# A change to a kernel

A Trainium2 kernel in raw Bass. Each change is traced through the code before it is run; then its result is given, and at the end why.

## The inputs

From the reference program:

~~~python
kernel_name = 'mk_xattn_ffn_d4_seqx_r8_77b4ba'
~~~

The reference program's inputs, by name, type and shape:

~~~text
x: float32 [16, 64, 512]
ctx_4096: float32 [16, 64, 512]
mask_1x1xSxS2_ff0: float32 [1, 1, 64, 64]
L0_xattn_Wq: float32 [64, 64]
L0_xattn_bq: float32 [64]
L0_xattn_Wk: float32 [64, 64]
L0_xattn_bk: float32 [64]
L0_xattn_Wv: float32 [64, 64]
L0_xattn_bv: float32 [64]
L0_xattn_Wo: float32 [64, 64]
L0_xattn_bo: float32 [64]
L0_ffn_A: float32 [8, 16, 512]
L0_ffn_B: float32 [8, 512, 16]
L0_ffn_Wr: float32 [8, 512]
L0_ffn_br: float32 [8]
L1_xattn_Wq: float32 [1536, 512]
L1_xattn_Wk: float32 [384, 512]
L1_xattn_Wv: float32 [384, 512]
L1_xattn_Wo: float32 [512, 1536]
L1_ffn_A: float32 [4, 16, 512]
L1_ffn_B: float32 [4, 512, 16]
L1_ffn_Wr: float32 [4, 512]
L2_xattn_q_proj_w: float32 [4096, 512]
L2_xattn_k_proj_w: float32 [1024, 512]
L2_xattn_v_proj_w: float32 [1024, 512]
L2_xattn_o_proj_w: float32 [512, 4096]
L2_xattn_q_norm_w: float32 [128]
L2_xattn_k_norm_w: float32 [128]
L2_ffn_W_base: float32 [512, 512]
L2_ffn_b_base: float32 [512]
L2_ffn_W_router: float32 [8, 512]
L2_ffn_b_router: float32 [8]
L2_ffn_lora_A: float32 [8, 512, 16]
L2_ffn_lora_B: float32 [8, 16, 512]
L3_xattn_Wq: float32 [512, 4096]
L3_xattn_Wk: float32 [512, 1024]
L3_xattn_Wv: float32 [512, 1024]
L3_xattn_Wo: float32 [4096, 512]
L3_xattn_q_norm_w: float32 [128]
L3_xattn_k_norm_w: float32 [128]
L3_ffn_weight_packed: int32 [4096, 32]
L3_ffn_weight_scales: float32 [4096]
L3_ffn_weight_zeros: float32 [4096]
L3_ffn_bias: float32 [512]
~~~

## The kernel

This version passes the check below. Parts that the changes do not touch are left out, as marked.

~~~python
from contextlib import ExitStack
import numpy as np
import concourse.bass as bass
from concourse import mybir
ALU = mybir.AluOpType
ACT = mybir.ActivationFunctionType
AX = mybir.AxisListType
F32 = mybir.dt.float32
F32R = mybir.dt.float32r
I32 = mybir.dt.int32
P = 128
D = 512
KD = D // P
B, S = 16, 64
T = B * S // P
HG = 4
NB = 2
W0 = 16
H0 = 8
PAD0 = W0 // 2
KW = D + W0
# ... lines 22 to 31 left out
        self.scale = float(d) ** -0.5
        self.steps = groups * T
        self.end = n0 + self.steps
        self.cols = HG * d + 2 * d
# ... lines 36 to 39 left out
class Experts:
    def __init__(self, experts, rank, dense, slot, c0):
        self.e, self.r, self.dense, self.slot, self.c0 = experts, rank, dense, slot, c0
        self.er = experts * rank
        self.cols = self.er + experts
def build(nc, a):
# ... lines 46 to 57 stand in the diff
        def at(name, shape, dt, offset):
            n = int(np.prod(shape[1:])) * 4
            return nc.alloc_sbuf_tensor_at(name, shape, dt, offset=offset), offset + (n + 31) // 32 * 32
        base = (used + 31) // 32 * 32
        X, o = at("x", [P, T, D], F32, base)
        HT_at = o
# ... lines 64 to 70 stand in the diff
            if s == 0:
                wo0_at = o
            wo_at = o
            WOh[s], o = at(f"wo_hi{s}", [P, HG, D], F32R, o)
            WOl[s], o = at(f"wo_lo{s}", [P, HG, D], F32R, o)
# ... lines 76 to 79 left out
        ident, o = at("ident", [P, P], F32, o)
        ident_r, o = at("ident_r", [P, P], F32R, o)
# ... lines 82 to 85 left out
        st, o = at("ln_stats", [P, T, 6], F32, o)
# ... lines 87 to 101 left out
        work = o
# ... lines 103 to 109 left out
        qT, o = at("qT", [P, HG * P], F32, o)
        kT, o = at("kT", [P, 2 * P], F32, o)
# ... lines 112 to 133 left out
        pair, o = at("pairs", [P, T, 8, 8], F32, o)
        pair2, o = at("pairs2", [P, T, 4, 4], F32, o)
        gates, o = at("gates", [P, T, 8], F32, o)
        assert o <= nc.sbuf_usable_end
        packed, o = at("packed", [P, 4, 256], I32, wo_at)
        low4, o = at("low4", [P, 4, 256], I32, o)
        wdq, o = at("w_dequant", [P, 4, 8, 32, 2], F32, o)
# ... lines 141 to 187 stand in the diff
        sems = {}
        def sem(name):
            if name not in sems:
                sems[name] = ctx.enter_context(nc.semaphore(name))
            return sems[name]
# ... lines 193 to 199 left out
        def prime(eng, who):
            for name in STEP[who]:
                eng.sem_inc(sem(name), START)
        def tile_of(H, k, t, s):
# ... lines 204 to 209 stand in the diff
            return ps["qT"] if t == 0 else ps[("y", "oT", "kT")[(t - 1) % 3]]
        def norm_bank(phase, t):
            if phase % 2:
                return ps[("q", "kv")[t % 2]]
            return ps[("s", "pT", "qT", "kT", "s", "pT", "s", "pT")[t]]
        @block.sync
        def _(sp):
            sp.dma_start(w0[:, :, :], a["w0"]).then_inc(sem("w0_in"), 16)
            sp.dma_start(b0[:, :], a["b0"]).then_inc(sem("b0_in"), 16)
            for h in range(T // 2):
# ... lines 220 to 226 stand in the diff
            sp.dma_start(knorm[:, :], a["knorm"]).then_inc(sem("small_in"), 16)
            sp.dma_start(rb[0][:, :], a["f0_rb"].partition_broadcast(P)).then_inc(sem("small_in"), 16)
            sp.dma_start(rb[1][:, :], a["f2_rb"].partition_broadcast(P)).then_inc(sem("small_in"), 16)
            sp.dma_start(tri[:, :], a["tri"].partition_broadcast(P)).then_inc(sem("small_in"), 16)
            sp.dma_start(bias[:, :], a["f2_bias"].partition_broadcast(P)).then_inc(sem("small_in"), 16)
            sp.dma_start(wsc[:, :, :], a["scales"].rearrange("(t p) g -> p t g", p=P)).then_inc(sem("small_in"), 16)
            sp.dma_start(wze[:, :, :], a["zeros"].rearrange("(t p) g -> p t g", p=P)).then_inc(sem("small_in"), 16)
            def load(c, k, src):
# ... lines 235 to 237 left out
                sp.dma_start(stage[c % 2][0:rows, 0:n], src).then_inc(sem(f"stage{c % 2}"), 16)
# ... lines 239 to 241 left out
            def load_group(l, g, name):
                for c in range(KD):
                    load(c, l.c0 + g * CHUNKS + c, a[name + "_qkv"][bass.ds(g, 1), c].rearrange("o p n -> (o p) n"))
                for c in range(2):
                    load(c, l.c0 + g * CHUNKS + KD + c,
# ... lines 247 to 258 stand in the diff
            load_experts(F1, a["f1_ar"])
            sp.wait_ge(sem("x_add"), L1.end)
            sp.dma_start(Bf[0:F1.er, :], a["f1_b"]).then_inc(sem("ff_in"), 16)
# ... lines 262 to 264 left out
            sp.wait_ge(sem("x_add"), L2.end)
            sp.dma_start(Bf[:, :], a["f2_b"]).then_inc(sem("ff_in"), 16)
# ... lines 267 to 269 left out
            sp.dma_start(bias[:, :], a["f3_bias"].partition_broadcast(P)).then_inc(sem("bias_in"), 16)
            sp.wait_ge(sem("y_mm"), L3.end - T)
            sp.dma_start(packed[:, :, :], a["packed"].rearrange("(t p) c -> p t c", p=P)).then_inc(sem("pk_in"), 16)
            for t in range(T):
                sp.wait_ge(sem("dense_add"), T + t + 1)
                sp.dma_start(a["out"][t * P:(t + 1) * P, :], X[:, t, :]).then_inc(sem("out"), 16)
            sp.wait_ge(sem("out"), 16 * T)
        @block.tensor
# ... lines 278 to 286 stand in the diff
                    pe.matmul(out, sh, mh, start=(k == 0), stop=False)
                    pe.matmul(out, sh, ml, start=False, stop=False)
                    last = pe.matmul(out, sl, mh, start=False, stop=(k == n - 1))
                return last
            def norm_T(phase, t):
# ... lines 292 to 296 left out
                for k in range(KD):
                    last = pe.transpose(bank[:, k * P:(k + 1) * P], xn[t % 2][:, k * P:(k + 1) * P], ident[:, :])
                last.then_inc(sem("ln_T"), 1)
            def windowed_attention():
                banks = ("q", "kv", "s", "qT", "kT", "pT")
                pe.wait_ge(sem("w0_in"), 16)
                for m in range(3 * T):
# ... lines 304 to 308 left out
                            pe.wait_ge(sem("v_ev"), (m - 6) // 2 + 1)
# ... lines 310 to 316 left out
                    pe.matmul(ps[banks[m % 6]][:, :], w0[:, j, :], moving, start=True, stop=True).then_inc(sem("l0_mm"), 1)
                def head_sums(w, h, m):
                    pe.wait_ge(sem("prod"), w * (T // 2) + (m + 1))
                    if m == 0:
                        pe.wait_ge(sem("dots_ev"), w + 1)
                    for e in range(2):
                        t = 2 * m + e
                        c = 32 * (t % 4)
# ... lines 325 to 401 stand in the diff
                wk = wdq[:, :, :, :, :].rearrange("p t g j e -> p t (g j e)")
                for o_ in range(4):
                    last = pe.transpose(bank[:, o_ * P:(o_ + 1) * P], wk[:, o_, k * P:(k + 1) * P], ident[:, :])
                last.then_inc(sem("wdq_T"), 1)
            def experts(f, phase, index, x_done, part=None):
                xf = index * T
                if f is None:
                    wh, wl, cols, n_dense = WQh[1], WQl[1], 0, T
                else:
                    wh, wl, cols, n_dense = WQh[f.slot], WQl[f.slot], f.cols, 0
# ... lines 412 to 431 left out
                def gates_T(h):
                    pe.wait_ge(sem("gated"), 2 * index + h + 1)
                    for j in range(4):
                        last = pe.transpose(ps[("qT", "kT")[h]][0:f.er, j * P:j * P + P],
# ... lines 436 to 488 left out
            def attention(l, phase, fill):
# ... lines 490 to 531 left out
                def transpose_p(n):
# ... lines 533 to 540 left out
                    else:
                        for hp in range(2):
                            last = pe.transpose(ps["pT"][:, hp * P:(hp + 1) * P], sc[:, hp * P:(hp + 1) * P],
                                                ident[:, :])
                    last.then_inc(sem("pT_mm"), 1)
                def values(n, v):
# ... lines 547 to 549 left out
                    if l.tiles == 2:
                        for b in range(NB):
                            c = slice(b * 2 * P, (b + 1) * 2 * P)
                            last = passes(ps["oT"][0:d, c], [(vh[v][:, b * d:(b + 1) * d], vl[v][:, b * d:(b + 1) * d],
                                                              pTh[:, c], pTl[:, c])])
                    else:
                        last = passes(ps["oT"][0:d, :], [(vh[v][:, 0:d], vl[v][:, 0:d], pTh[:, :], pTl[:, :])])
# ... lines 557 to 621 left out
                                fill[1]()
                project_out(l.end - 1, T - 1, slots[1], 0, spare=6)
# ... lines 624 to 629 stand in the diff
            attention(L1, 2, ahead(F1, 3, 1, L1.end))
            experts(F1, 3, 1, L1.end)
            attention(L2, 4, ahead(F2, 5, 2, L2.end))
            experts(F2, 5, 2, L2.end)
            attention(L3, 6, ahead(None, 7, 3, L3.end))
            experts(None, 7, 3, L3.end)
        @block.scalar
# ... lines 637 to 643 stand in the diff
            def copy(out, in_):
                return act.activation(out, in_, ACT.Copy)
            def cut_hi(c, k, out, rows, n, src_view=None):
# ... lines 647 to 650 left out
                copy(out, src).then_inc(sem("w_hi"), 1)
            def cut_experts(f, only=None):
                n = f.cols + (D if f.dense else 0)
                for c in range(KD) if only is None else (only,):
                    cut_hi(c, f.c0 + c, WQh[f.slot][:, c, 0:n], P, n)
# ... lines 656 to 663 left out
            def norm_x(phase, t):
# ... lines 665 to 667 left out
                act.activation(xn[t % 2][:, :], X[:, t, :], ACT.Identity, bias=shift[:, t:t + 1],
                               scale=rstd[:, t:t + 1]).then_inc(sem("ln_xn"), 1)
# ... lines 670 to 673 left out
            def windowed_attention():
                act.wait_ge(sem("b0_in"), 16)
                for m in range(3 * T):
# ... lines 677 to 679 left out
                        continue
                    dst = (q0[:, t, :], K0[:, t, PAD0:PAD0 + D])[j]
# ... lines 682 to 722 stand in the diff
                    act.wait_ge(sem("lr_mm"), index * T + max(t, 1) + 1)
                    copy(lr[:, t, 0:f.cols], lr_bank(t, f.cols)).then_inc(sem("lr_ev"), 1)
                def gate_exp(h):
                    if index < 2:
                        act.wait_ge(sem("gate_in"), 2 * index + h + 1)
# ... lines 728 to 732 left out
                         ps[("qT", "kT")[h]][0:f.er, :]).then_inc(sem("gT_ev"), 1)
# ... lines 734 to 766 left out
                copy(WQh[1][:, k, 0:D], ps[("qT", "kT", "s", "pT")[k]][:, :]).then_inc(sem("wdq_hi"), 1)
            def attention(l, f, phase):
                d = l.d
                def v_and_squares(n, v):
                    act.wait_ge(sem("kv_mm"), n + 1)
                    act.wait_ge(sem("av_mm"), n - 3)
                    kv = ps["kv"][:, 0:l.tiles * 2 * d].rearrange("p (j c) -> p j c", j=l.tiles)
# ... lines 774 to 786 left out
                         ps["qT"][0:d, :].rearrange("p (h b q) -> p h b q", h=HG, b=NB)).then_inc(sem("qT_ev"), 1)
                def exps(n):
                    act.wait_ge(sem("ssub"), n + 1)
                    act.activation(sc[:, 0:4 * l.keys], sc[:, 0:4 * l.keys], ACT.Exp,
                                   scale=1.0 if l.masked else l.scale).then_inc(sem("exp"), 1)
                def pT_out(n):
# ... lines 793 to 795 left out
                        copy(pTh[:, :], ps["pT"][:, :]).then_inc(sem("pT_hi"), 1)
                    else:
                        for b in range(NB):
                            last = copy(pTh[b * S:(b + 1) * S, b * 2 * P:(b + 1) * 2 * P],
# ... lines 800 to 805 left out
                def oT_out(n):
# ... lines 807 to 809 left out
                        copy(by_head(oTh), from_batch(ps["oT"])).then_inc(sem("oT_hi"), 1)
                        return
                    copy(by_head(oTh)[:, :, 0:3], from_batch(ps["oT"])[:, :, 0:3])
                    for c in range(3):
                        last = copy(oTh[d:P, c * P:(c + 1) * P].rearrange("p (b q) -> p b q", b=NB), tail_of(c))
# ... lines 815 to 885 left out
            def cut_ctx(c):
                act.wait_ge(sem("ctxT_in"), 16)
                copy(HTh[:, c, :, :, 0], ctxT[:, c, :].rearrange("p (b j) -> p b j", b=B)).then_inc(sem("ctx_hi"), 1)
            windowed_attention()
            norm_x(1, 0)
            norm_x(1, 1)
            for t in range(4):
# ... lines 893 to 899 stand in the diff
            experts(F0, 1, cuts)
# ... lines 901 to 912 left out
                    norm_x(7, t + 2)
# ... lines 914 to 920 stand in the diff
                return pool.tensor_tensor(out, in0, in1, ALU.subtract)
            def cut_lo(c, k, out, hi, rows, n, src_view=None):
# ... lines 923 to 926 left out
                sub(out, src, hi.bitcast(F32)).then_inc(sem("w_lo"), 1)
            def cut_experts(f, chunks=range(KD)):
                n = f.cols + (D if f.dense else 0)
                for c in chunks:
                    cut_lo(c, f.c0 + c, WQl[f.slot][:, c, 0:n], WQh[f.slot][:, c, 0:n], P, n)
# ... lines 932 to 987 left out
            def add_bias(phase, tiles):
                for t in tiles:
                    pool.wait_ge(sem("ln_xn"), phase * T + t + 1)
# ... lines 991 to 1018 stand in the diff
                sub(HTl[:, c, :, :, 0], ctxT[:, c, :].rearrange("p (b j) -> p b j", b=B),
                    HTh[:, c, :, :, 0].bitcast(F32)).then_inc(sem("ctx_lo"), 1)
# ... lines 1021 to 1046 left out
            pool.wait_ge(sem("bias_in"), 16)
            add_bias(7, range(T))
# ... lines 1049 to 1057 stand in the diff
                ins.then_inc(sem("dve_link"), 1)
                dve.wait_ge(sem("dve_link"), links[0])
            def sub(out, in0, in1):
                return dve.tensor_tensor(out, in0, in1, ALU.subtract)
            def stats(t):
                dve.bn_stats(st[:, t, :], X[:, t, :]).then_inc(sem("ln_st"), 1)
            def mean_var(phase, h):
                for t in range(4 * h, 4 * h + 4):
                    dve.wait_ge(sem("ln_st"), phase * T + t + 1)
                    dve.bn_aggr(mv[:, t, :], st[:, t, :]).then_inc(sem("ln_mv"), 1)
# ... lines 1068 to 1071 left out
            def windowed_attention():
                for pad in (K0, V0):
                    dve.memset(pad[:, :, 0:PAD0], 0.0)
                    dve.memset(pad[:, :, PAD0 + D:KW], 0.0).then_inc(sem("pads"), 1)
                dve.memset(mx0[:, :], -3.0e38).then_inc(sem("max_l0"), 1)
# ... lines 1077 to 1080 left out
                                      b0[:, 2:3], None, ALU.add).then_inc(sem("v_ev"), 1)
# ... lines 1082 to 1105 left out
                dve.wait_ge(sem("pads"), 2)
                dve.wait_ge(sem("l0_ev"), 2 * T)
# ... lines 1108 to 1114 stand in the diff
                    dve.tensor_tensor(pair_of[m][:, :, :], q0[:, tt, :], K0[:, tt, bass.ds(w, D)],
                                      ALU.mult).then_inc(sem("prod"), 1)
# ... lines 1117 to 1123 left out
                            if m == 0:
                                running_max(i * 2 + (h - 2))
# ... lines 1126 to 1192 stand in the diff
                dve.wait_ge(sem("lr_ev"), index * T + 4 * h + 4)
                if index == 0:
                    dve.wait_ge(sem("small_in"), SMALL)
                logits = lr[:, tt, f.er:f.er + e]
                over_e = lambda v: v[:, tt].unsqueeze(2).to_broadcast([P, 4, e])
                zv, ev, wv, gv = z[:, tt, 0:e], z2[:, tt, 0:e], z3[:, tt, 0:e], gates[:, tt, 0:e]
                pv, qv = pair[:, tt, 0:e, 0:e], pair2[:, tt, :, :]
# ... lines 1200 to 1250 left out
            def experts(f, phase):
                index = (phase - 1) // 2
                dense = (lambda *tiles: dense_add(0, tiles)) if f.dense else (lambda *tiles: None)
                def x_update(t):
                    dve.wait_ge(sem("ff_mm"), index * T + t + 1)
                    dve.tensor_tensor(X[:, t, :], X[:, t, :], ps[("oT", "y", "q", "kv")[t % 4]][:, :], ALU.add)\
                        .then_inc(sem("x_ff"), 1)
# ... lines 1258 to 1301 left out
                    kv = ps["kv"][:, 0:l.tiles * 2 * d].rearrange("p (j c) -> p j c", j=l.tiles)
# ... lines 1303 to 1320 left out
                    kv = ps["kv"][:, 0:l.tiles * 2 * d].rearrange("p (j c) -> p j c", j=l.tiles)[:, :, 0:d]
# ... lines 1322 to 1336 left out
                    src = ps["kT"][0:d, 0:l.tiles * P]
# ... lines 1338 to 1367 left out
                        sub(pTl[:, :], ps["pT"][:, :], pTh[:, :].bitcast(F32)).then_inc(sem("pT_lo"), 1)
# ... lines 1369 to 1379 left out
                        sub(by_head(oTl), from_batch(ps["oT"]), by_head(oTh).bitcast(F32)).then_inc(sem("oT_lo"), 1)
# ... lines 1381 to 1388 left out
                def x_update(n, t):
                    dve.wait_ge(sem("y_mm"), n + 1)
                    dve.tensor_tensor(X[:, t, :], X[:, t, :], ps["y"][:, :], ALU.add).then_inc(sem("x_add"), 1)
# ... lines 1392 to 1506 left out
def kernel(**inputs):
# ... lines 1508 to 1511 left out
    def pair_rows(w):
        out = np.zeros((P, P), w.dtype)
        out[:S, :S] = w.T
        out[S:, S:] = w.T
        return out
# ... lines 1517 to 1521 left out
    def group_out(wo, groups, d):
        w = wo.reshape(groups, HG, d, D)
        if HG * d == 3 * P:
            w = np.concatenate([w[:, 0:3], w[:, 3].reshape(groups, 3, P - d, D)], 2)
        return np.ascontiguousarray(w.transpose(0, 2, 1, 3).reshape(groups, P, -1))
    def rows(w):
        return np.ascontiguousarray(w.T.reshape(KD, P, -1))
# ... lines 1529 to 1538 stand in the diff
        "ctxT": np.ascontiguousarray(v["ctx_4096"].reshape(B * S, D).T.reshape(KD, P, B * S)),
        "mask": v["mask_1x1xSxS2_ff0"].reshape(S, S),
# ... lines 1541 to 1549 stand in the diff
        "f0_b": np.ascontiguousarray(v["L0_ffn_B"].transpose(0, 2, 1).reshape(P, D)),
        "f0_rb": v["L0_ffn_br"],
        "f1_ar": rows(np.concatenate([ranks(v["L1_ffn_A"]), v["L1_ffn_Wr"]], 0)),
        "f1_b": np.ascontiguousarray(v["L1_ffn_B"].transpose(0, 2, 1).reshape(64, D)),
# ... lines 1554 to 1579 left out
~~~

## The check

Each version is built for the chip and then run in the instruction-level simulator with its race detector on. The run must end, and the outputs must be finite and agree with the reference within bounds. A version can fail by a data race, a semaphore race, a deadlock, NaN or inf, wrong values, a read of memory that it has not written, or a refusal by the build. The simulator fills memory that was never written with NaN and refuses most reads of bytes that still belong to an earlier tile.

## Change 1, to the kernel above

~~~diff
--- before.py
+++ after.py
@@ -46,12 +46,26 @@
     L1 = Attention(4, 96, 2, None, False, 1, START, 4)
     L2 = Attention(8, 128, 1, 1e-5, True, 0, L1.end, L1.c0 + CHUNKS * 4 + 4)
     L3 = Attention(8, 128, 2, 1e-6, False, 1, L2.end, L2.c0 + CHUNKS * 8 + 4)
-    F0 = Experts(8, 16, False, 0, 0)
+    F0 = Experts(8, 16, False, 2, 0)
     F1 = Experts(4, 16, False, 1, L1.c0 + CHUNKS * 4)
     F2 = Experts(8, 16, True, 0, L2.c0 + CHUNKS * 8)
     SMALL = 16 * 10
-    SUMS = 6
-    SUM_AT = (7, 9, 13, 15, 16 + 1, 16 + 5)
+    HD = S // H0
+    RING = 6
+    steps0 = [(p, w) for p in range(2) for w in range(W0)]
+    direct = lambda p, w: w >= W0 - 2 or (p == 0 and w < 2)
+    added = []
+    pair_no, released = {}, []
+    for j, (p, w) in enumerate(steps0):
+        if direct(p, w) or w % 2 == 0:
+            added.append(j)
+        if not direct(p, w) and w % 2 == 0:
+            pair_no[j] = len(pair_no)
+    for j, (p, w) in enumerate(steps0):
+        if j in added:
+            released.append(("acc_mm", 4 * added.index(j) + 4))
+        else:
+            released.append(("pair", pair_no[j - 1] + 1))
     NORM0 = L1.steps
     with ExitStack() as ctx:
         used = nc.sbuf_usable_end - nc.sbuf_bytes_remaining
@@ -64,7 +78,7 @@
         HTh, o_e = at("hT_hi", [P, KD, B, S, 2], F32R, o)
         HTl, o = at("hT_lo", [P, KD, B, S, 2], F32R, o_e)
         w_at = o
-        WQh = [None, None]; WQl = [None, None]; WOh = [None, None]; WOl = [None, None]
+        WQh = [None] * 3; WQl = [None] * 3; WOh = [None, None]; WOl = [None, None]
         for s in range(2):
             WQh[s], o = at(f"wqkv_hi{s}", [P, KD, QC], F32R, o)
             WQl[s], o = at(f"wqkv_lo{s}", [P, KD, QC], F32R, o)
@@ -141,47 +155,36 @@
         assert o <= w_end
         wsc, o = at("w_scales", [P, 4, 8], F32, bias_at)
         wze, o = at("w_zeros", [P, 4, 8], F32, o)
-        dots, o = at("dots", [P, W0 + 1, D], F32, w_at)
-        ctxn, _ = at("ctxn", [P, T, D], F32, w_at)
+        WQh[2], o = at("f0_hi", [P, KD, F0.cols], F32R, w_at)
+        WQl[2], o = at("f0_lo", [P, KD, F0.cols], F32R, o)
+        ctxn, _ = at("ctxn", [P, T, D], F32, o)
+        o_bh, o = at("o_by_head", [P, HD, D], F32, o)
+        assert o <= wo0_at
+        ctxT, o = at("ctxT", [P, KD, B * S], F32, wo0_at)
+        v0_at = o
+        V0, o = at("v_padded", [P, T, KW], F32, o)
+        o_l0, _ = at("o_l0", [P, T, D], F32, o)
         K0, o = at("k_padded", [P, T, KW], F32, o)
-        V0, o = at("v_padded", [P, T, KW], F32, o)
         E0, o = at("head_sum", [P, 2, 32], F32, o)
-        ETr, o = at("head_spread", [P, T, P], F32R, o)
         w0, o = at("w_l0", [P, 4, P], F32, o)
         b0, o = at("b_l0", [P, 4], F32, o)
         assert o <= w_end
+        dots, o = at("dots", [P, W0, D], F32, HT_at)
+        Vb, o = at("v_by_head", [P, HD, KW], F32, o)
+        pairs_at = [o, o + 4 * 2 * D]
+        assert o + 2 * 4 * 2 * D <= w_at
         q0, o = at("q_l0", [P, T, D], F32, work)
-        mx0, o = at("max_l0", [P, D], F32, o)
-        rspread = [None, None]
-        spread_of = [None, None]
-        for s in range(2):
-            spread_of[s], o = at(f"head_spread_of{s}", [P, P], F32R, o)
-            rspread[s], o = at(f"rec_spread{s}", [P, D], F32, o)
-        pair_of = [None] * 4
-        for s in range(2):
-            pair_of[s], o = at(f"prods{s}", [P, 2, D], F32, o)
+        pairs_at += [o, o + 4 * 2 * D]
+        mx0, o = at("max_l0", [P, D], F32, o + 2 * 4 * 2 * D)
+        rec, o = at("rec_l0", [P, D], F32, o)
         assert o <= nc.sbuf_usable_end
-        ETs, o = at("head_spread_in", [P, T, P], F32, HT_at)
-        for s in range(2, 4):
-            pair_of[s], o = at(f"prods{s}", [P, 2, D], F32, o)
-        assert o <= w_at
+        pair_of = [at(f"prods{s}", [P, 2, D], F32, pairs_at[s])[0] for s in range(4)]
         qk_prod = [pair_of[t // 2][:, t % 2, :] for t in range(T)]
-        o = work
-        psumd = [None] * 4
-        for s in range(4):
-            psumd[s], o = at(f"prod_pair{s}", [P, D], F32, o)
-        rec, o = at("rec_l0", [P, D], F32, o)
-        rech, o = at("rec_hi", [P, D], F32R, o)
-        recl, o = at("rec_lo", [P, D], F32R, o)
-        ctxT, o = at("ctxT", [P, KD, B * S], F32, wo0_at)
-        assert o == wo0_at + 4 * KD * B * S and o >= w_at + 4 * (W0 + 1) * D
-        pv_prod = qk_prod[0:4] + [None] * 4
-        for s in range(4, 8):
-            pv_prod[s], o = at(f"pv_prod{s}", [P, D], F32, o)
-        o0, o = at("o_l0", [P, D], F32, o)
-        assert o <= w_at + 4 * (W0 + 1) * D + 4 * T * KW
-        eh = HTh.ap().rearrange("p k b j s -> p (k b j s)").rearrange("p (w t) -> p w t", w=W0)
-        el = HTl.ap().rearrange("p k b j s -> p (k b j s)").rearrange("p (w t) -> p w t", w=W0)
+        slot_bytes = 4 * 4 * D
+        prod_at = (work, work + slot_bytes, pairs_at[0], pairs_at[2], v0_at, v0_at + slot_bytes)
+        prod_of = [at(f"pv_prod{s}", [P, 4, D], F32, prod_at[s])[0] for s in range(RING)]
+        with nc.psum_tensor("ps_acc", [P, 4, 512], F32) as ps_acc:
+            pass
         ps = {}
         for name in ("q", "kv", "qT", "kT", "s", "pT", "oT", "y"):
             ps[name] = ctx.enter_context(nc.psum_tensor("ps_" + name, [P, 512], F32))
@@ -204,6 +207,11 @@
             return H[:, k, 2 * t:2 * t + 2, :, s].rearrange("p b j -> p (b j)")
         def row(t3, i):
             return t3[:, bass.ds(i, 1), :].rearrange("p a b -> p (a b)")
+        def bh_rows(t):
+            r = 32 * (t % 4) + 16 * (t // 4)
+            return slice(r, r + 16)
+        e_bank = lambda j: ps[("s", "pT", "oT")[j % 3]]
+        out_bank = lambda t: ps[("s", "pT", "oT", "y")[t % 4]]
         def lr_bank(t, cols):
             return ps["kT"][:, 256 * t:256 * t + cols] if t < 2 else ps[("s", "pT")[t % 2]][:, 0:cols]
         def dense_bank(t):
@@ -220,7 +228,6 @@
                 sp.dma_start(ctxn[:, 2 * h:2 * h + 2, :], a["ctx"][2 * h * P:2 * (h + 1) * P, :].rearrange("(t p) d -> p t d", p=P))\
                     .then_inc(sem(f"ctx_in{h}"), 16)
             sp.dma_start(E0[:, :, :], a["head_sum"]).then_inc(sem("e_in"), 16)
-            sp.dma_start(ETs[:, :, :], a["head_spread"]).then_inc(sem("e_in"), 16)
             sp.dma_start(ident[:, :], a["ident"]).then_inc(sem("small_in"), 16)
             sp.dma_start(mask[0:S, :], a["mask"]).then_inc(sem("small_in"), 16)
             sp.dma_start(mask[S:P, :], a["mask"]).then_inc(sem("small_in"), 16)
@@ -247,12 +254,22 @@
                          a[name + "_o"][bass.ds(g, 1), :, c * STG:c * STG + l.o_cols(c)].rearrange("o p n -> (o p) n"))
             for c in range(2):
                 load(c, F0.c0 + c, a["f0_ar"][c])
-            sp.wait_ge(sem("e_lo"), W0 // 2)
-            sp.wait_ge(sem("e_lo_odd"), W0 // 2)
-            sp.dma_start(ctxT[:, :, :], a["ctxT"].rearrange("k p t -> p k t")).then_inc(sem("ctxT_in"), 16)
+            sp.wait_ge(sem("pads"), 2)
+            for t in range(T):
+                sp.wait_ge(sem("v_ev"), t + 1)
+                for k in range(4):
+                    sp.dma_start(Vb[bh_rows(t), 2 * k:2 * k + 2, :], V0[32 * k:32 * k + 32, t, :]).then_inc(sem("vb_in"), 16)
             for c in range(2, KD):
                 load(c, F0.c0 + c, a["f0_ar"][c])
-            sp.wait_ge(sem("x_l0"), T + 1)
+            sp.dma_start(ctxT[:, :, :], a["ctxT"].rearrange("k p t -> p k t")).then_inc(sem("ctxT_in"), 16)
+            for k in range(3):
+                if k < 2:
+                    sp.wait_ge(sem("o_first"), k + 1)
+                else:
+                    sp.wait_ge(sem("o_last"), 1)
+                for t in range(T):
+                    sp.dma_start(o_l0[32 * k:32 * k + 32, t, :], o_bh[bh_rows(t), 2 * k:2 * k + 2, :]).then_inc(sem(f"o_in{t}"), 16)
+            sp.wait_ge(sem("x_l0"), T)
             sp.dma_start(Bf[:, :], a["f0_b"]).then_inc(sem("ff_in"), 16)
             for g in range(0, L1.groups):
                 load_group(L1, g, "l1")
@@ -278,9 +295,6 @@
         def _(pe):
             prime(pe, "pe")
             pe.sem_inc(sem("sum_mm"), 4)
-            pe.sem_inc(sem("spread_mm"), 2 * W0)
-            pe.sem_inc(sem("windowsum_mm"), 3)
-            pe.sem_inc(sem("y_l0"), 1)
             def passes(out, groups):
                 n = len(groups)
                 for k, (sh, sl, mh, ml) in enumerate(groups):
@@ -325,77 +339,46 @@
                         last = pe.matmul(ps[("y", "oT")[h]][c:c + 32, :], E0[:, t // 4, :], qk_prod[t],
                                          start=(t < 4), stop=(t >= 4))
                     last.then_inc(sem("sum_mm"), 1)
-                pe.wait_ge(sem("e_in"), 32)
+                pe.wait_ge(sem("e_in"), 16)
                 for i in range(0, W0 // 2):
                     for h in range(2):
                         for m in range(T // 2):
                             head_sums(i * 2 + h, h, m)
                 pe.wait_ge(sem("dots_ev"), W0 + 2)
-                banks = ("q", "kv", "qT", "kT")
-                def spread(t, h, u):
-                    j = t * W0 + u
-                    pe.wait_ge(sem("pv"), j + 1)
-                    pe.matmul(ps[banks[u % 4]][:, :], spread_of[h][:, :], eh[:, u, :], start=True, stop=False)
-                    pe.matmul(ps[banks[u % 4]][:, :], spread_of[h][:, :], el[:, u, :], start=False,
-                              stop=True).then_inc(sem("spread_mm"), 1)
-                def windowsum(t, h, k):
-                    if k == 0:
-                        pe.wait_ge(sem("o_l0"), t + 1)
-                    if k % 3 == 2:
-                        pe.wait_ge(sem("quad"), t * 2 + (k // 3 + 1))
+                def add_products(j):
+                    p, w = steps0[j]
+                    if direct(p, w):
+                        pe.wait_ge(sem("pv"), j + 1)
                     else:
-                        pe.wait_ge(sem("pair"), t * (W0 // 2) + (k // 3 * 4 + k % 3 + 5))
-                    pe.matmul(ps[("s", "pT")[h]][:, :], ident[:, :], psumd[k % 3][:, :], start=(k == 0),
-                              stop=(k == SUMS - 1), skip_group_check=True).then_inc(sem("windowsum_mm"), 1)
-                def weight_sum():
-                    for w in range(W0):
-                        pe.wait_ge(sem(("e_lo", "e_lo_odd")[w % 2]), w // 2 + 1)
-                        for part, last in ((eh, False), (el, w == W0 - 1)):
-                            ins = pe.matmul(ps["oT"][:, :], ident_r[:, :], part[:, w, :],
-                                            start=(w == 0 and part is eh), stop=last)
-                    ins.then_inc(sem("e_sum"), 1)
-                def rec_spread(t, h):
-                    pe.wait_ge(sem("rec_lo"), 1)
-                    pe.wait_ge(sem("rspread_ev"), t + 1)
-                    pe.matmul(ps["y"][:, :], spread_of[h][:, :], rech[:, :], start=True, stop=False)
-                    pe.matmul(ps["y"][:, :], spread_of[h][:, :], recl[:, :], start=False, stop=True)\
-                        .then_inc(sem("rspread_mm"), 1)
+                        pe.wait_ge(sem("pair"), pair_no[j] + 1)
+                    for d in range(4):
+                        if j == W0:
+                            pe.wait_ge(sem("acc_ev"), d + 1)
+                        pe.matmul(ps_acc[:, d, :], ident[:, :], prod_of[j % RING][:, d, :], start=(w == 0),
+                                  stop=(w == W0 - 1), skip_group_check=True).then_inc(sem("acc_mm"), 1)
+                def weight_sum(w):
+                    pe.wait_ge(sem("e_exp"), w + 1)
+                    pe.matmul(ps["y"][:, :], ident[:, :], dots[:, w, :], start=(w == 0), stop=(w == W0 - 1),
+                              skip_group_check=True).then_inc(sem("e_sum"), 1)
                 def out(t):
-                    pe.wait_ge(sem("o_l0"), t + 3)
-                    pe.wait_ge(sem("x_l0"), t + 1)
-                    pe.matmul(ps["oT"][:, :], w0[:, 3, :], o0[:, :], start=True, stop=True).then_inc(sem("y_l0"), 1)
-                pe.wait_ge(sem("e_cast"), 2)
-                weight_sum()
-                for i in range(0, T // 2):
-                    for h in range(2):
-                        t = i * 2 + h
-                        pe.wait_ge(sem("spread_of"), t + 1)
-                        for u in range(W0):
-                            spread(t, h, u)
-                            if u in SUM_AT:
-                                windowsum(t, h, SUM_AT.index(u))
-                            elif u + W0 in SUM_AT and h == 1:
-                                windowsum(t - 1, 0, SUM_AT.index(u + W0))
-                            elif u + W0 in SUM_AT:
-                                if i > 0:
-                                    windowsum(t - 1, 1, SUM_AT.index(u + W0))
-                            if u == W0 - 2:
-                                rec_spread(t, h)
-                            if u == 11 and h == 1:
-                                out(t - 1)
-                            elif u == 11:
-                                if i > 0:
-                                    out(t - 1)
-                windowsum(T - 1, 1, SUMS - 2)
-                pe.wait_ge(sem("pair"), T * (W0 // 2) + 3)
-                pe.matmul(ps["pT"][:, :], ident[:, :], psumd[2][:, :], start=False, stop=False, skip_group_check=True)
-                pe.wait_ge(sem("last_pair"), 1)
-                pe.matmul(ps["pT"][:, :], ident[:, :], psumd[3][:, :], start=False, stop=True, skip_group_check=True)\
-                    .then_inc(sem("windowsum_mm"), 1)
-                pe.wait_ge(sem("pv"), T * W0 + 2)
+                    pe.wait_ge(sem(f"o_in{t}"), 64)
+                    if t >= 4:
+                        pe.wait_ge(sem("x_l0"), t - 3)
+                    pe.matmul(out_bank(t)[:, :], w0[:, 3, :], o_l0[:, t, :], start=True, stop=True).then_inc(sem("y_l0"), 1)
+                pe.wait_ge(sem("small_in"), SMALL)
+                pe.wait_ge(sem("e_cast"), 1)
+                for j in added:
+                    if j == W0:
+                        for w in range(W0 // 2, W0):
+                            weight_sum(w)
+                    add_products(j)
+                    if j < W0 and added.index(j) < W0 // 2:
+                        weight_sum(added.index(j))
+                pe.wait_ge(sem("rec"), 1)
+                for t in range(T):
+                    out(t)
                 norm_T(1, 0)
                 norm_T(1, 1)
-                out(T - 1)
             def dequantised_T(k):
                 pe.wait_ge(sem("wdq"), 2)
                 bank = ps[("qT", "kT", "s", "pT")[k]]
@@ -624,6 +607,7 @@
             windowed_attention()
             for t in range(2, 4):
                 norm_T(1, t)
+            pe.wait_ge(sem("x_l0"), T)
             experts(F0, 1, 0, 0)
             def ahead(*of):
                 return [(lambda k=k: experts(*of, part=k)) for k in range(2)]
@@ -637,7 +621,6 @@
         def _(act):
             prime(act, "act")
             act.sem_inc(sem("dots_ev"), 2)
-            act.sem_inc(sem("rspread_ev"), 1)
             for h in range(T // 2):
                 act.dma_start(X[:, 2 * h:2 * h + 2, :], a["x"][2 * h * P:2 * (h + 1) * P, :].rearrange("(t p) d -> p t d", p=P))\
                     .then_inc(sem(f"x_in{h}"), 16)
@@ -682,41 +665,44 @@
                     act.wait_ge(sem("l0_mm"), m + 1)
                     act.activation(dst, ps[("q", "kv", "s", "qT", "kT", "pT")[m % 6]][:, :], ACT.Identity, bias=b0[:, j:j + 1])\
                         .then_inc(sem("l0_ev"), 1)
-                act.wait_ge(sem("e_in"), 32)
-                copy(ETr[:, :, :], ETs[:, :, :]).then_inc(sem("e_cast"), 1)
-                def dots_out(w, h):
+                def dots_out(w):
                     act.wait_ge(sem("sum_mm"), w * (T // 2) + (T // 2 + 4))
-                    copy(row(dots, w + 1), ps[("y", "oT")[h]][:, :]).then_inc(sem("dots_ev"), 1)
-                for i in range(0, W0 // 2):
-                    for h in range(2):
-                        dots_out(i * 2 + h, h)
-                act.wait_ge(sem("small_in"), SMALL)
-                copy(ident_r[:, :], ident[:, :]).then_inc(sem("e_cast"), 1)
-                act.wait_ge(sem("e_cast"), 1)
-                for i in range(0, W0 // 2):
-                    for h in range(2):
-                        w = i * 2 + h
-                        act.wait_ge(sem("e_sub"), w + 1)
-                        act.activation(row(dots, w + 1), row(dots, w + 1), ACT.Exp, scale=float(S // H0) ** -0.5)\
-                            .then_inc(sem("e_exp"), 1)
-                    for h in range(2):
-                        w = i * 2 + h
-                        act.wait_ge(sem("e_exp"), w + 1)
-                        copy(row(eh, w), row(dots, w + 1)).then_inc(sem("e_hi"), 1)
-                for i in range(0, T // 2):
-                    for h in range(2):
-                        t = i * 2 + h
-                        act.wait_ge(sem("spread_mm"), t * W0 + W0)
-                        copy(spread_of[h][:, :], row(ETr, t)).then_inc(sem("spread_of"), 1)
-                        if h == 0:
-                            act.wait_ge(sem("rec"), 1)
-                            if i > T // 2 - 2:
-                                cut_experts(F0)
-                            if i < 1:
-                                copy(rech[:, :], rec[:, :]).then_inc(sem("rec_hi"), 1)
-                        act.wait_ge(sem("rspread_mm"), t + 1)
-                        act.wait_ge(sem("o_l0"), t + 1)
-                        copy(rspread[h][:, :], ps["y"][:, :]).then_inc(sem("rspread_ev"), 1)
+                    copy(dots[:, w, :], ps[("y", "oT")[w % 2]][:, :]).then_inc(sem("dots_ev"), 1)
+                def exp_of(w, out):
+                    return act.activation(out, dots[:, w, :], ACT.Exp, scale=float(HD) ** -0.5)
+                def first_weights(w):
+                    if w < 6:
+                        act.wait_ge(sem("e_sub"), w // 2 + 1)
+                    else:
+                        act.wait_ge(sem("e_sub_pool"), w - 5)
+                    if w >= 3:
+                        act.wait_ge(sem("pv"), w - 2)
+                    exp_of(w, e_bank(w)[:, :]).then_inc(sem("e_ps"), 1)
+                    exp_of(w, dots[:, w, :]).then_inc(sem("e_exp"), 1)
+                def second_weights(w):
+                    act.wait_ge(sem("e_exp"), w + 1)
+                    act.wait_ge(sem("pv"), W0 + w - 2)
+                    copy(e_bank(W0 + w)[:, :], dots[:, w, :]).then_inc(sem("e_ps"), 1)
+                def acc_out(d):
+                    act.wait_ge(sem("acc_mm"), 4 * (added.index(W0) - 1) + d + 1)
+                    copy(o_bh[:, d, :], ps_acc[:, d, :]).then_inc(sem("acc_ev"), 1)
+                for w in range(W0):
+                    dots_out(w)
+                    if w == 2:
+                        act.wait_ge(sem("small_in"), SMALL)
+                        copy(ident_r[:, :], ident[:, :]).then_inc(sem("e_cast"), 1)
+                    if 4 <= w < 4 + KD:
+                        cut_experts(F0, w - 4)
+                for w in range(W0):
+                    first_weights(w)
+                for w in range(W0):
+                    if w == 3:
+                        for d in range(4):
+                            acc_out(d)
+                    second_weights(w)
+                act.wait_ge(sem("o_last"), 2)
+                for t in range(T):
+                    act.dma_start(o_l0[96:128, t, :], o_bh[bh_rows(t), 6:8, :]).then_inc(sem(f"o_in{t}"), 16)
             def experts(f, phase, cuts):
                 index = (phase - 1) // 2
                 def low_rank(t):
@@ -893,7 +879,7 @@
                 norm_hi(1, t)
                 if t < 2:
                     norm_x(1, t + 2)
-            act.wait_ge(sem("x_l0"), T + 1)
+            act.wait_ge(sem("x_l0"), T)
             cuts = cuts_of(L1, (0, 0, 2, 2, 2))
             cuts[0] = [lambda: cut_ctx(0), lambda: cut_ctx(1)]
             cuts[1] = [lambda: cut_ctx(2), lambda: cut_ctx(3)]
@@ -914,7 +900,6 @@
         @block.gpsimd
         def _(pool):
             prime(pool, "pool")
-            pool.sem_inc(sem("pair"), 4)
             pool.memset(mhalf[:, :], -0.5).then_inc(sem("mhalf"), 1)
             pool.wait_ge(sem("mhalf"), 1)
             def sub(out, in0, in1):
@@ -991,28 +976,25 @@
                     pool.tensor_tensor(X[:, t, :], X[:, t, :], bias[:, :], ALU.add).then_inc(sem("bias_add"), 1)
             norm_rstd(0, 0)
             norm_rstd(0, 1)
-            for i in range(0, W0 // 2):
-                pool.wait_ge(sem("e_hi"), i * 2 + 1)
-                sub(row(el, i * 2), row(dots, i * 2 + 1), row(eh, i * 2).bitcast(F32)).then_inc(sem("e_lo"), 1)
-            def pair_sum(i, h):
-                pool.wait_ge(sem("pv"), (i * 4 + h) * 2 + 6)
-                pool.wait_ge(sem("windowsum_mm"), i * 3 + min(h + 1, 3))
-                pool.tensor_tensor(psumd[h][:, :], pv_prod[2 * h][:, :], pv_prod[2 * h + 1][:, :], ALU.add)\
-                    .then_inc(sem("pair"), 1)
-            def pairs(first, end):
-                for i in range(first, end):
-                    for h in range(4):
-                        pair_sum(i, h)
-                    pool.wait_ge(sem("pair"), i * 4 + 8)
-                    pool.tensor_tensor(psumd[2][:, :], psumd[2][:, :], psumd[3][:, :], ALU.add).then_inc(sem("quad"), 1)
-            pairs(0, 12)
-            cut_experts(F0, (0, 1))
-            pairs(12, 14)
-            cut_experts(F0, (2, 3))
+            cut_experts(F0)
+            pool.wait_ge(sem("max_l0"), W0 + 1)
+            for w in range(6, W0):
+                sub(dots[:, w, :], dots[:, w, :], mx0[:, :]).then_inc(sem("e_sub_pool"), 1)
+            def pair_sum(j):
+                pool.wait_ge(sem("pv"), j + 2)
+                even, odd = prod_of[j % RING], prod_of[j % RING + 1]
+                pool.tensor_tensor(even[:, :, :], even[:, :, :], odd[:, :, :], ALU.add).then_inc(sem("pair"), 1)
+            def over_sum(k):
+                pool.wait_ge(sem("acc_ev"), 2 * k + 2)
+                pool.wait_ge(sem("rec"), 1)
+                oo = o_bh[:, 2 * k:2 * k + 2, :]
+                pool.tensor_tensor(oo, oo, rec[:, :].unsqueeze(1).to_broadcast([P, 2, D]), ALU.mult).then_inc(sem("o_first"), 1)
+            for j in pair_no:
+                if j == W0 + 10:
+                    over_sum(0)
+                    over_sum(1)
+                pair_sum(j)
             norm_rstd(1, 0)
-            pairs(14, 2 * T - 1)
-            for h in range(3):
-                pair_sum(2 * T - 1, h)
             norm_rstd(1, 1)
             def cut_ctx(c):
                 pool.wait_ge(sem("ctx_hi"), c + 1)
@@ -1049,9 +1031,6 @@
         @block.vector
         def _(dve):
             prime(dve, "dve")
-            dve.sem_inc(sem("pv"), 4)
-            dve.sem_inc(sem("o_l0"), 2)
-            dve.sem_inc(sem("x_l0"), 1)
             links = [0]
             def link(ins):
                 links[0] += 1
@@ -1108,7 +1087,7 @@
                 def running_max(w):
                     dve.wait_ge(sem("dots_ev"), w + 3)
                     dve.wait_ge(sem("max_l0"), w + 1)
-                    dve.tensor_tensor(mx0[:, :], mx0[:, :], row(dots, w + 1), ALU.max).then_inc(sem("max_l0"), 1)
+                    dve.tensor_tensor(mx0[:, :], mx0[:, :], dots[:, w, :], ALU.max).then_inc(sem("max_l0"), 1)
                 def products(w, m):
                     dve.wait_ge(sem("sum_mm"), w * (T // 2) + (m + 1))
                     tt = slice(2 * m, 2 * m + 2)
@@ -1126,67 +1105,48 @@
                 running_max(W0 - 2)
                 dve.wait_ge(sem("dots_ev"), W0 + 2)
                 dve.wait_ge(sem("max_l0"), W0)
-                dve.tensor_tensor(mx0[:, :], mx0[:, :], dots[:, W0, :], ALU.max).then_inc(sem("max_l0"), 1)
+                dve.tensor_tensor(mx0[:, :], mx0[:, :], dots[:, W0 - 1, :], ALU.max).then_inc(sem("max_l0"), 1)
                 dve.wait_ge(sem("max_l0"), W0 + 1)
-                for w in range(0, W0, 2):
-                    sub(dots[:, w + 1:w + 3, :], dots[:, w + 1:w + 3, :],
-                        mx0[:, :].unsqueeze(1).to_broadcast([P, 2, D])).then_inc(sem("e_sub"), 2)
-                for w in range(1, W0, 2):
-                    dve.wait_ge(sem("e_hi"), w + 1)
-                    sub(el[:, w, :], dots[:, w + 1, :], eh[:, w, :].bitcast(F32)).then_inc(sem("e_lo_odd"), 1)
-                banks = ("q", "kv", "qT", "kT")
-                def weighted(t, u):
-                    j = t * W0 + u
-                    dve.wait_ge(sem("spread_mm"), j + (1 + 2 * W0))
-                    dve.wait_ge(sem("pair"), t * (W0 // 2) + (u // 2 + 1))
-                    dve.tensor_tensor(pv_prod[u % 8][:, :], ps[banks[u % 4]][:, :],
-                                      V0[:, bass.ds(t, 1), u:u + D].rearrange("p a b -> p (a b)"), ALU.mult)\
-                        .then_inc(sem("pv"), 1)
-                def over_sum(t, h):
-                    dve.wait_ge(sem("windowsum_mm"), t * SUMS + (SUMS + 3))
-                    dve.wait_ge(sem("rspread_ev"), t + 2)
+                for w in range(0, 6, 2):
+                    sub(dots[:, w:w + 2, :], dots[:, w:w + 2, :],
+                        mx0[:, :].unsqueeze(1).to_broadcast([P, 2, D])).then_inc(sem("e_sub"), 1)
+                def weighted(j):
+                    p, w = steps0[j]
+                    dve.wait_ge(sem("e_ps"), j + 1)
+                    if j >= RING:
+                        name, count = released[j - RING]
+                        dve.wait_ge(sem(name), count)
+                    dve.tensor_tensor(prod_of[j % RING][:, :, :], e_bank(j)[:, :].unsqueeze(1).to_broadcast([P, 4, D]),
+                                      Vb[:, 4 * p:4 * p + 4, w:w + D], ALU.mult).then_inc(sem("pv"), 1)
+                def over_sum(k):
+                    dve.wait_ge(sem("acc_mm"), 4 * (len(added) - 1) + 2 * k + 2)
+                    dve.tensor_tensor(o_bh[:, 4 + 2 * k:6 + 2 * k, :], ps_acc[:, 2 * k:2 * k + 2, :],
+                                      rec[:, :].unsqueeze(1).to_broadcast([P, 2, D]), ALU.mult).then_inc(sem("o_last"), 1)
+                def x_update(t):
                     dve.wait_ge(sem("y_l0"), t + 1)
-                    dve.tensor_tensor(o0[:, :], ps[("s", "pT")[h]][:, :], rspread[h][:, :], ALU.mult)\
-                        .then_inc(sem("o_l0"), 1)
-                def x_update(t):
-                    dve.wait_ge(sem("y_l0"), t + 2)
-                    dve.scalar_tensor_tensor(row(X, t), ps["oT"][:, :], b0[:, 3:4], row(X, t), ALU.add, ALU.add)\
+                    dve.scalar_tensor_tensor(X[:, t, :], out_bank(t)[:, :], b0[:, 3:4], X[:, t, :], ALU.add, ALU.add)\
                         .then_inc(sem("x_l0"), 1)
                 def stats_l0(t):
-                    dve.wait_ge(sem("x_l0"), t + 2)
-                    dve.bn_stats(row(st, t), row(X, t)).then_inc(sem("ln_st"), 1)
-                def tile(t, h, first=False):
-                    for u in range(W0):
-                        weighted(t, u)
-                        if u == 7 and not first:
-                            over_sum(t - 1, 1 - h)
-                        elif u == 12 and not first:
-                            x_update(t - 1)
-                        elif u == 14 and not first:
+                    dve.wait_ge(sem("x_l0"), t + 1)
+                    stats(t)
+                dve.wait_ge(sem("vb_in"), 16 * 4 * T)
+                for j in range(2 * W0):
+                    weighted(j)
+                    if j == W0 + 6:
+                        dve.wait_ge(sem("e_sum"), W0)
+                        dve.reciprocal(rec[:, :], ps["y"][:, :]).then_inc(sem("rec"), 1)
+                dve.wait_ge(sem("rec"), 1)
+                over_sum(0)
+                over_sum(1)
+                for h in range(2):
+                    for t in range(4 * h, 4 * h + 4):
+                        x_update(t)
+                        if t % 4:
                             stats_l0(t - 1)
-                        elif u == 6 and first:
-                            dve.wait_ge(sem("e_sum"), 1)
-                            dve.reciprocal(rec[:, :], ps["oT"][:, :]).then_inc(sem("rec"), 1)
-                            dve.wait_ge(sem("rec_hi"), 1)
-                            sub(recl[:, :], rec[:, :], rech[:, :].bitcast(F32)).then_inc(sem("rec_lo"), 1)
-                tile(0, 0, first=True)
-                tile(1, 1)
-                for i in range(1, T // 4 + 1):
-                    for h in range(2):
-                        tile(i * 2 + h, h)
-                mean_var(1, 0)
-                for i in range(T // 4 + 1, T // 2):
-                    for h in range(2):
-                        tile(i * 2 + h, h)
-                dve.wait_ge(sem("pv"), T * W0 + 4)
-                dve.wait_ge(sem("quad"), 2 * T - 1)
-                dve.tensor_tensor(psumd[3][:, :], pv_prod[6][:, :], pv_prod[7][:, :], ALU.add).then_inc(sem("last_pair"), 1)
-                over_sum(T - 1, 1)
+                    stats_l0(4 * h + 3)
+                    mean_var(1, h)
                 norm_lo(1, 0)
                 norm_lo(1, 1)
-                x_update(T - 1)
-                stats_l0(T - 1)
-                mean_var(1, 1)
             def gating(f, index, h, meanwhile=lambda: None):
                 e = f.e
                 tt = slice(4 * h, 4 * h + 4)
@@ -1529,10 +1489,14 @@
     ranks = lambda w: w.reshape(-1, D)
     c = np.arange(P)
     head = np.zeros((P, 2, 32), f32)
-    spread = np.zeros((P, T, P), f32)
-    for t in range(T):
-        head[c, t // 4, t // 4 * 16 + c // 8] = 1.0
-        spread[t % 4 * 32 + t // 4 * 16 + c // 8, t, c] = 1.0
+    for j in range(2):
+        head[c, j, j * 16 + c // 8] = 1.0
+    bh, dd = c // 8, c % 8
+    by_head = np.empty(P, int)
+    by_head[dd // 2 * 32 + bh * 2 + dd % 2] = c
+    w0 = {n: pair_rows(v["L0_xattn_W" + n]) for n in "qkvo"}
+    b0 = {n: np.tile(v["L0_xattn_b" + n], 2) for n in "qkvo"}
+    w0["v"], b0["v"], w0["o"] = w0["v"][:, by_head], b0["v"][by_head], w0["o"][by_head]
     arrays = {
         "x": v["x"].reshape(B * S, D),
         "ctx": v["ctx_4096"].reshape(B * S, D),
@@ -1541,9 +1505,8 @@
         "ident": np.eye(P, dtype=f32),
         "tri": np.tril(np.ones((4, 4), f32), -1).reshape(16),
         "head_sum": head,
-        "head_spread": spread,
-        "w0": np.ascontiguousarray(np.stack([pair_rows(v["L0_xattn_W" + n]) for n in "qkvo"], 1)),
-        "b0": np.ascontiguousarray(np.stack([np.tile(v["L0_xattn_b" + n], 2) for n in "qkvo"], 1)),
+        "w0": np.ascontiguousarray(np.stack([w0[n] for n in "qkvo"], 1)),
+        "b0": np.ascontiguousarray(np.stack([b0[n] for n in "qkvo"], 1)),
         "knorm": np.ascontiguousarray(np.stack([v["L2_xattn_q_norm_w"], v["L2_xattn_k_norm_w"],
                                                 v["L3_xattn_q_norm_w"], v["L3_xattn_k_norm_w"]], 1)),
         "f0_ar": rows(np.concatenate([ranks(v["L0_ffn_A"]), v["L0_ffn_Wr"]], 0)),
~~~

### Trace

1. The hunks, in order.
 - Constants: F0 moves to slot 2. `HD=8`, `RING=6`, `steps0`, `added`, `pair_no` and `released` are new.
 - `WQh`/`WQl` get three entries.
 - Layout: `f0_hi/lo`, `ctxn`, `o_bh`, `ctxT`, `V0`, `o_l0`, `K0`, `dots`, `Vb`, pair buffers, six product slots and `ps_acc` are placed.
 - Helpers: `bh_rows`, `e_bank`, `out_bank`.
 - SP: head-spread load dropped; 32 DMAs into `Vb`; ctxT moved; 24 DMAs into `o_l0`; `x_l0` wait T.
 - PE: primes dropped; `add_products`, `weight_sum` and `out` rewritten; `x_l0` wait before the experts.
 - ACT: exps into PSUM and into `dots`, `acc_out`, 8 DMAs.
 - Pool: subtracts for w 6 to 15, 13 pair sums, `over_sum`.
 - DVE: `weighted` over 32 steps, `rec`, `over_sum`, `x_update`.
 - Host: V and O weights permuted; spread table removed.

2. Lists. For p=0, `added` holds j=0,1,2,4,6,8,10,12,14,15 (indices 0 to 9). For p=1 it holds 16,18,...,28,30,31 (indices 10 to 18). That is 19 entries, so `acc_mm` ends at 76. `pair_no` has j=2,...,12 (0 to 5) and 16,...,28 (6 to 12). Is `pair_no[j - 1]` always defined? The steps outside `added` are j=3..13 odd and 17..29 odd, and each predecessor is a key. Closed.

3. SBUF space from `HT_at`. HT holds 2*32768 = 65536 bytes. `dots` 32768 + `Vb` 16896 + two pairs 8192 = 57856. From `w_at`: f0 2176*2, then 16384 for `ctxn`/`o_bh`, is 20736. The old equality at `assert o == wo0_at + ...` gives at least 18432 below `wo0_at`. L2 needs 768 columns, so the two WQ tensors take at least 24576, and the assert holds. From `wo0_at`: 16384+16896+16896+256+2048+32 = 52512, against 16384+24576+16384 = 57344 for the remaining weight slots. The definition of `w_end` is left out. The work area: 16384+8192+2048+2048 = 28672, less than the former 31744. Closed as far as printed.

4. Slot overlap. Slots are 8192 bytes. Slots 0 and 1 cover `q0`; slot 2 covers pairs 0 and 1; slot 3 covers pairs 2 and 3; slots 4 and 5 take 16384 of V0's 16896. Could DVE overwrite V0 before the DMAs read it? `dve.wait_ge(sem("vb_in"), 16 * 4 * T)` is 512, and 8*4 DMAs of 16 make exactly 512. The Trainium skill's DMA page warns about in-flight DMAs sharing a semaphore at partial counts; here only the full total is awaited. Slots 2 and 3 were last read by PE head sums; DVE has waited `dots_ev` 18, which follows the last `sum_mm`. Closed.

5. V rows. `by_head[dd//2*32 + bh*2 + dd%2] = c`, so rows 32k..32k+31 hold bh-major pairs dd=2k, 2k+1. The destination `Vb[bh_rows(t), 2*k:2*k+2, :]` walks bh, then the two dims, then 528 columns, the same order as 32 source rows. The written shapes are [16,2,528] and [32,528], equal at 16896 elements. The step along partitions is only in dim 0 on both sides. Whether the builder asks for identical shapes is not shown, so nothing is concluded from it. The columns of `w0["v"]`, bias v and rows of `w0["o"]` are permuted alike. bias o stays unpermuted, right for output rows. SP waits `pads` 2 and `v_ev` t+1 before reading V0, so the margins are written.

6. PSUM. `ps_acc` takes four banks, then is released, so it overlays q, kv, qT, kT if allocation restarts at the same place. Live at the same time are s, pT, oT for `e_bank` and y for `weight_sum`: no overlap. Each matmul writes one bank of 512 fp32. All layer-0 projections were evacuated before the first `pv`, as DVE waits `l0_ev` 2T and did the V evacuation itself.

7. Exps. ACT `first_weights(0)` waits `e_sub` 1; w=5 waits 3, and three subtracts give 3; w=6 waits `e_sub_pool` 1; w=15 waits 10, and Pool makes 10. Pool waits `max_l0` 17 = memset 1 + 16 maxima. Bank reuse: w=3 waits `pv` 1, the read of bank s by j=0. `second_weights(0)` is j=16, bank pT, last read by j=13; it waits `pv` 14. w=15 is j=31, waits 29, covering j=28. Is the in-place exp ahead of the copy? `e_exp` w+1 closes it.

8. Products ring. j=6 waits `released[0]` = `acc_mm` 4. j=8 waits `released[2]` = `acc_mm` 12, index 2 finished. j=9 waits `released[3]` = `pair` 1, pair j=2. j=22 waits `released[16]` = 44. j=31 waits `released[25]` = pair of 24, index 10, count 11. Pair operands: even j gives j%6 in {0,2,4}, so the +1 slot exists, and the wait is `pv` j+2. PE reads the sum after `pair` count+1. Each overwrite has its reader closed.

9. Could the half change cycle? PE finishes index 9 after `pv` 16, giving `acc_mm` 40. ACT at w=3 waits 37..40, having already issued j=16..18. DVE needs for j=18 `released[12]` = 32. PE at j=16 first runs weight sums 8..15, which need `e_exp` 16. ACT reaches that with `pv` 13, and DVE reaches it through pairs from Pool. Then each bank d waits `acc_ev` d+1. Next, DVE waits `e_sum` 16 after j=22: all 16 are issued (8 beside indices 0..7, 8 at j=16). Pool stops before j=26 for `rec` 1; DVE got to j=22 needing only index 10 and pairs up to 16. No cycle.

10. Normalising. Pool's `over_sum(k)` waits `acc_ev` 2k+2, both rows copied by ACT. DVE's waits `acc_mm` 74 and 76, the finish of banks 0,1 and of 2,3, so PE never writes a bank DVE reads. DVE has one PSUM input, Pool none. `rec` was awaited by DVE itself before use.

11. Return trip. Each `o_in{t}` gets three SP DMAs and one ACT DMA, 64 exactly. Sources are ordered by `o_first` 1, 2 and `o_last` 1, 2. `o_l0` overlays `K0`: its last read is before the last two maxima, and `rec` lies behind that. `o_bh` overlays `ctxn`, consumed by the projections. SP's stage loads before this need ACT cuts at w=4 and w=5 and the first two of Pool's `cut_experts(F0)`, which precedes all pair sums, so SP is not held.

12. Tail. `out(4)` waits `x_l0` 1 before reusing s. DVE waits `y_l0` t+1 with the prime gone; the printed `x_l0` waits all fell by one. Statistics run 0,1,2,3 then `mean_var(1, 0)`, likewise 4..7. HT rewrites in phase 1 follow `mean_var`, after every reader of `dots`, `Vb` and slot 2. `norm_T(1, 0)` into q follows `out(7)`, behind `o_last` 2. PE's wait for `x_l0` T protects s and pT from the experts' low-rank results.

13. F0 in slot 2: the cuts write [P, 4, 136] at `w_at`, where nothing live lies, since `dots` moved to HT and `ctxn` starts past 4352 bytes. Hidden uses of `f.slot` cannot be checked.

14. Weighing: no fault was found. The riskiest access is DVE's product writes into V0's bytes, closed by `dve.wait_ge(sem("vb_in"), 16 * 4 * T)`. What remains open is the unequal written shapes of the DMAs and the hidden lines. The forecast is that the version passes.

Verdict before the run: it passes the check (chance of passing: 80 in 100).

### Result

The version passed the check. It also gave the right result on a Trainium2 chip.

## Why change 1 passed

A near version failed with a data race:

~~~text
RaceCondition: Single-core race (core 0)
READ(pv_prod2_144) without proper synchronization with prior op WRITE(pv_prod2_144) which is DVE instruction #123, but this READ is only synchronized with DVE instructions through #122.
Prior Instruction I-19378 : DVE TensorTensor wait:S[e_ps]>=3 out=[dt.float32@pv_prod2_144_set:[[2048, 128], [1, 2048]]] in=[dt.float32@ps_oT_set:[[512, 128], [0, 4], [1, 512]], dt.float32@v_by_head_134_set+2:[[4224, 128], [528, 4], [1, 512]]] op=AluOpType.mult  update:S[pv]++1
[cut]
~~~

From that version to this one:

~~~diff
--- before.py
+++ after.py
@@ -901,5 +901,4 @@
         def _(pool):
             prime(pool, "pool")
-            pool.sem_inc(sem("pair"), 4)
             pool.memset(mhalf[:, :], -0.5).then_inc(sem("mhalf"), 1)
             pool.wait_ge(sem("mhalf"), 1)
~~~

The risk is the start value of `pair`. The product ring counts from zero: PE waits `pe.wait_ge(sem("pair"), pair_no[j] + 1)`, and DVE's reuse waits take `pair_no[j - 1] + 1` from `released`. Only Pool's 13 pair sums, each behind `pool.wait_ge(sem("pv"), j + 2)`, now raise it. The old scheme gave it a head start with `pool.sem_inc(sem("pair"), 4)`, and this change deletes that line.

The near version kept it. At j=2 PE waits for `pair` 1, which the prime alone meets. PE's last real order is `pv` 2, from j=1, so it reads slot 2 before DVE's j=2 product is ordered. The message fits: the unordered write is DVE #123 to `pv_prod2`, waiting `e_ps` 3 (j=2), and the READ is covered only through #122. The reader is not named; PE's matmul for j=2 is likely, since Pool waits `pv` 4. DVE's `pair` waits would have been early by four as well, for instance j=9 waiting for 1 (not run alone).

The rule comes from the code: on a semaphore primed with four, a threshold counted from zero is met four increments early, and one of four or less proves nothing.

The trace in hindsight. The forecast was right. Step 8 came nearest: "PE reads the sum after `pair` count+1" is true, and its counts 1 and 11 recount correctly. That holds only if `pair` starts at 0, which the step did not test; step 1 leaves the removed Pool prime out.

Step 12 is false in "the printed `x_l0` waits all fell by one": the SP, ACT and statistics waits did, but PE's in `out` went from `t + 1` to `t - 3`, under `t >= 4`.

Steps 3 (`w_end`), 12 (HT rewrites) and 13 (uses of `f.slot`) rested partly on left-out lines. The result settles the doubt about unequal DMA shapes in step 5.

To carry over. When a rewrite keeps a semaphore's name but recounts its waits from zero, find every `sem_inc` prime on that name and check that the first wait cannot be met by the prime alone.
